# A change to a kernel

A Trainium2 kernel in raw Bass. Each change is traced through the code before it is run; then its result is given, and at the end why.

## The inputs

From the reference program:

~~~python
kernel_name = 'mk_vit_tower_d1_tok_img1024_r4_d50052'
~~~

The reference program's inputs, by name, type and shape:

~~~text
x: float32 [16, 256, 256, 1]
L0_tok_Wa: float32 [1024, 1]
L0_tok_ba: float32 [1]
L0_tok_Wd1: float32 [3072, 3]
L0_tok_bd1: float32 [3]
L0_tok_Wd2: float32 [12288, 3]
L0_tok_bd2: float32 [3]
L0_tok_Wd3: float32 [49152, 3]
L0_tok_bd3: float32 [3]
L0_attn_Wq: float32 [256, 256]
L0_attn_bq: float32 [256]
L0_attn_Wk: float32 [256, 256]
L0_attn_bk: float32 [256]
L0_attn_Wv: float32 [256, 256]
L0_attn_bv: float32 [256]
L0_ffn_w1: float32 [1024, 256]
L0_ffn_b1: float32 [1024]
L0_ffn_w2: float32 [256, 1024]
L0_ffn_b2: float32 [256]
~~~

## The kernel

This version passes the check below. Parts that the changes do not touch are left out, as marked.

~~~python
from contextlib import ExitStack
import concourse.bass as bass
from concourse import mybir
ALU = mybir.AluOpType
ACT = mybir.ActivationFunctionType
AX_X = mybir.AxisListType.X
F32 = mybir.dt.float32
BF16 = mybir.dt.bfloat16
FP16 = mybir.dt.float16
FP8 = mybir.dt.float8e4
I32 = mybir.dt.int32
P = 128
IMAGES = 16
PAIRS = IMAGES // 2
TOK = 256
E = 256
HEADS = 16
HD = E // HEADS
W = 64
HID = 4 * E
EPS = 1e-5
BIG = 3.0e38
PARTS = ((0, 0), (0, 1), (0, 2), (1, 0), (1, 1), (2, 0))
KROWS = HD * len(PARTS)
VW = HD + 1
XC = 8 * 128
D1, D2, D3, DA = 0, 768, 960, 1008
OFF = dict(load_h=-6, ln1_stats=-4, ln1_rstd=-3, ln1_norm=-2, n1_hi=-2, n1_lo=-1, tr1=0, qt=1, q_rest=3, q_mid=4,
           q_low=5, put_q=6, kt=3, k_rest=5, k_mid=6, k_low=7, put_k=8, get0=8, get1=12, sa=12, v=12, v_again=13, max0=16, mt0=18,
           max1=20, mt1=22, load_res=22, sb=20, pv=21, ae0=25, ae1=29, res=30, ln2_stats=31, ln2_rstd=32, ln2_norm=33,
           n2_hi=34, n2_lo=35, tr2=36, up0=37, up1=38, up2=39, up3=40, down=42, out_add=45, store=46)
TOFF = dict(x_load=-28, wave_cols=-23, wave_rows=-22, wave_2=-21, wave_3=-20, dot0=-21, dot1=-21, dot2=-18, dots_2=-18,
            dots_3=-17, sums=-17, logits=-16, expo=-15, gates=-15, scale_deep=-14, scale_1=-13, merge_3=-13, merge_2=-12,
            merge_lo=-11, merge_hi=-10, merge_even=-9, merge_odd=-8, h_store=-7)
FIRST_SLOT = min(TOFF.values())
FIRST_ROUND, LAST_ROUND = 3, 6
LAST_SLOT = 8 * (IMAGES - 1) + max(OFF.values())
W_GROUPS = (dict(max=-8, sum=-7, scale=-7, split=-6, matrices=(0, 3)),
            dict(max=20, sum=22, scale=22, split=24, matrices=(3, 4)))
WARM_UP = {20: 12}
W2_SLOT = 27
GENERAL = ((0, 0, "up3", 0), (0, 1, "tr1", 1), (1, 1, "qt", 0), (2, 0, "down", 1), (3, 0, "kt", 0), (4, 0, "tr2", 1),
           (4, 1, "v", 0), (5, 0, "up0", 1), (6, 0, "up1", 0), (7, 0, "up2", 1))
BANK = {name: bank for _, _, name, bank in GENERAL}
HI_LO = ((0, 0), (0, 1), (1, 0))
N_SCALE = 2.0 ** 11
W_TOP = 2.0 ** 14
W_LEAST = 2.0 ** -100
class Image:
    def __init__(self, r, c):
        self.r, self.c = r, c
        self.par = c % 2
        self.static = isinstance(r, int)
    def count(self, per, add=0):
        k = per * self.c + add
        return k if self.static else self.r * (2 * per) + k
    def half(self, per, add=0):
        k = per * (self.c // 2) + add
        return k if self.static else self.r * per + k
    def past(self, n):
        return not self.static or self.c >= n
    def back(self, n):
        return Image(self.r, self.c - n)
class Slot:
    def __init__(self, r, s):
        self.r, self.s = r, s
        self.static = isinstance(r, int)
    def image(self, off):
        c, rest = divmod(self.s - off, 8)
        if rest or (self.static and not 0 <= c < IMAGES):
            return None
        return Image(self.r, c)
    def stage(self, name):
        return self.image(OFF[name])
    def heads(self, name):
        for j in range(8):
            i = self.image(OFF[name] + j)
            if i is not None:
                yield i, j
    def pair(self, name):
        k, rest = divmod(self.s - TOFF[name], 16)
        if rest or (self.static and not 0 <= k < PAIRS):
            return None
        return Pair(self.r, k)
class Pair:
    def __init__(self, r, k):
        self.r, self.k = r, k
        self.static = isinstance(r, int)
    def count(self, per, add=0):
        k = per * self.k + add
        return k if self.static else self.r * per + k
    def index(self):
        return self.k if self.static else self.r + self.k
    def past(self, n):
        return not self.static or self.k >= n
def run_slots(engine, body):
    for s in range(FIRST_SLOT, 16 * FIRST_ROUND):
        body(Slot(0, s))
    with engine.Fori(FIRST_ROUND, LAST_ROUND) as r:
        for s in range(16):
            body(Slot(r, s))
    for s in range(16 * LAST_ROUND, LAST_SLOT + 1):
        body(Slot(0, s))
def build(nc, x, wqkv, w1, w2, wtok, small, rows, consts, bf16_ones, out):
    h_dram = nc.dram_tensor("h_dram", [IMAGES, TOK, E], F32, kind="Internal").ap()
    qk_dram = nc.dram_tensor("qk_dram", [2, 2, 3, E, TOK], BF16, kind="Internal").ap()
    with ExitStack() as ctx:
        def sb(name, shape, dt=F32):
            return ctx.enter_context(nc.sbuf_tensor(name, shape, dt))
        def ps(name, shape):
            return ctx.enter_context(nc.psum_tensor(name, shape, F32))
        def sem(name):
            return ctx.enter_context(nc.semaphore(name))
        wqkv_sb = sb("wqkv_sb", [P, 3, 2, E])
        w1_sb = sb("w1_sb", [P, 2, HID])
        wqkv_16 = sb("wqkv_16", [P, 2, 3, 2, E], FP16)
# ... lines 117 to 123 left out
        w2_q = sb("w2_q", [P, HID // P, E], FP8)
        wtok_sb = sb("wtok_sb", [P, 3 * DA + 16])
        small_sb = sb("small_sb", [P, 16])
        rows_sb = sb("rows_sb", [P, 2 * E + 10])
        consts_sb = sb("consts_sb", [P, 2 * P + 20])
        b2_q = sb("b2_q", [P, E], FP16)
        ident_bf = sb("ident_bf", [P, P], BF16)
        ident_16 = sb("ident_16", [P, P], FP16)
        minus_half = sb("minus_half", [P, 2])
        n_scale = sb("n_scale", [P, 2])
        eps = sb("eps", [P, 2])
        ident = consts_sb[:, 0:P]
        same_image = consts_sb[:, P:2 * P]
        logit_scale = consts_sb[:, 2 * P:2 * P + 10]
        gate_scale = consts_sb[:, 2 * P + 10:2 * P + 20]
        bq, bk, b1 = small_sb[:, 0:2], small_sb[:, 2:4], small_sb[:, 4:12]
        phantoms, floor = small_sb[:, 12:14], small_sb[:, 14:16]
        bv, b2, logit_bias = rows_sb[:, 0:E], rows_sb[:, E:2 * E], rows_sb[:, 2 * E:2 * E + 10]
        xb = sb("xb", [P, 8, P])
        low = sb("low", [P, 8, W])
        high = sb("high", [P, 8, W])
        merged = sb("merged", [P, 8, P])
        det = sb("det", [P, DA + 16])
        apx1 = sb("apx1", [P, 4, W])
        apx2 = sb("apx2", [P, 2, W // 2])
        dot_junk = sb("dot_junk", [P, 3 * DA + 16])
        dots = sb("dots", [P, 10])
        logit = sb("logit", [P, 10])
        logit_max = sb("logit_max", [P, 3])
        expo = sb("expo", [P, 10])
        gate_den = sb("gate_den", [P, 4])
        gate = sb("gate", [P, 10])
        apx3 = det[:, DA:DA + 16].rearrange("p (a b) -> p a b", a=1)
        def bands(at, rows_):
            n = rows_ * 16 * rows_
            return [det[:, at + b * n:at + (b + 1) * n].rearrange("p (a b) -> p a b", a=rows_) for b in range(3)]
        det1, det2, det3 = bands(D1, 4), bands(D2, 2), bands(D3, 1)
        h1 = sb("h1", [P, 2, 2, E])
        stats = sb("stats", [P, 2, 6])
        mean_var = sb("mean_var", [P, 2, 2])
        var_eps = sb("var_eps", [P, 2])
        rstd = sb("rstd", [P, 2])
        n1 = sb("n1", [P, 2, E])
        n1_16 = sb("n1_16", [P, 2, 2, E], FP16)
        n1t = sb("n1t", [P, 2, 2, 2, 6 * W], FP16)
        parts = [sb(f"parts_{t}", [P, 3, 2, TOK], BF16) for t in "qk"]
        rest = [sb(f"rest_{t}", [P, 2, TOK]) for t in "qk"]
        stack = [sb(f"stack_{t}", [KROWS + 1, 2, HEADS, TOK], BF16) for t in "qk"]
        vals = sb("vals", [P, 2, HEADS, 4 * VW])
        maxes = sb("maxes", [P, 2, 2, HEADS])
        neg_max = sb("neg_max", [P, 2, 2, HEADS], BF16)
        ghost_in = sb("ghost_in", [P, 2, 2, HEADS])
        ghost = sb("ghost", [P, 2, 2, HEADS])
        neg_max_row = sb("neg_max_row", [8, 2, TOK], BF16)
        probs = sb("probs", [P, 4, 320])
        den = sb("den", [P, 2, 8])
        rden = sb("rden", [P, 2, 8])
        att = sb("att", [P, 2, E])
        res = sb("res", [P, 2, 2, E])
        h2 = sb("h2", [P, 2, 2, E])
        stats2 = sb("stats2", [P, 2, 6])
        mean_var2 = sb("mean_var2", [P, 2, 2])
        var_eps2 = sb("var_eps2", [P, 2])
        rstd2 = sb("rstd2", [P, 2])
        n2 = sb("n2", [P, 2, E])
        n2_16 = sb("n2_16", [P, 2, 2, E], FP16)
        n2t = sb("n2t", [P, 2, 2, TOK], FP16)
        hid_q = sb("hid_q", [P, HID // P, TOK], FP8)
        mlp_q = sb("mlp_q", [P, 2, E], FP16)
        final = sb("final", [P, 2, E])
        ps_a = ps("ps_a", [P, 2, 512])
        ps_b = ps("ps_b", [P, 2, 512])
        ps_o = ps("ps_o", [P, 2, 512])
        ps_g = ps("ps_g", [P, 2, 512])
        row_ps = [ps_o[:, g, 384:512].bitcast(BF16)[0:8, :] for g in range(2)]
        w_sum_ps = ps_g[:, BANK["up1"], 0:4]
        sums_ps = ps_g[:, BANK["up3"], 0:10]
        w_in = sem("w_in")
        tok_w_in = sem("tok_w_in")
        const_in = sem("const_in")
        x_in = sem("x_in")
        h_stored = sem("h_stored")
        h1_in = [sem(f"h1_in{k}") for k in range(2)]
        res_in = [sem(f"res_in{k}") for k in range(2)]
        qk_put = [sem(f"qk_put{k}") for k in range(2)]
        qk_got = [[sem(f"qk_got{g}{k}") for k in range(2)] for g in range(2)]
        row_in = [[sem(f"row_in{g}{k}") for k in range(2)] for g in range(2)]
        stored = sem("stored")
        S = {n: sem(n) for n in (
            "vals_set", "w_ready", "w_abs_in", "w_sum_done", "w_scale_in", "w_hi", "w_lo",
            "cols_split", "waved", "waved_deep", "dotted", "sums_done", "logits_in", "logits_ok", "expo_done", "scaled", "scaled_deep", "merged",
            "stats1", "rstd1_ready", "n1_ready", "tr1_done", "n1t_ready", "qt_done", "kt_done",
            "q_full", "k_full", "q_high", "k_high", "n1_hi", "n1_lo", "n2_hi", "n2_lo", "scale1", "scale2", "q_rest", "k_rest", "q_mid", "k_mid", "q_low", "k_low",
            "v_done", "vals_in", "vals_ready", "sa_done", "max_done", "neg_max_ready", "mt_done", "row_ready", "ghost_ready",
            "sb_done", "exp_done", "pv_done", "att_half", "h2_ready", "stats2_ready", "rstd2_ready", "n2_ready",
            "tr2_done", "n2t_ready", "up_done", "relu_done", "down_done", "mlp_ready", "final_ready", "pool_step", "eps1", "eps2")}
        emptied = {"tr1": ("n1t_ready", 1, 0), "qt": ("q_full", 1, 0), "kt": ("k_full", 1, 0), "v": ("vals_in", 1, 0),
                   "tr2": ("n2t_ready", 1, 0),
                   "up0": ("relu_done", 4, 0), "up1": ("relu_done", 4, 1), "up2": ("relu_done", 4, 2),
                   "up3": ("relu_done", 4, 3), "down": ("mlp_ready", 1, 0)}
        def wait_bank(pe, slot, stage):
            bank = BANK[stage]
            order = [(s, n) for s, _, n, b in GENERAL if b == bank]
            at = [n for _, n in order].index(stage)
            for back in range(1, 60):
                turn, k = divmod(at - back, len(order))
                s8, name = order[k]
                when = slot.s - slot.s % 8 + 8 * turn + s8
                if slot.static and not 0 <= (when - OFF[name]) // 8 < IMAGES:
                    continue
                sem_name, per, add = emptied[name]
                pe.wait_ge(S[sem_name], Slot(slot.r, when).stage(name).count(per, add + 1))
                return
        def wait_all(engine, *waits):
            ready = [(semaphore, value if isinstance(value, int) else engine.to_reg(value)) for semaphore, value in waits]
            for semaphore, value in ready:
                engine.wait_ge(semaphore, value)
        def wavelet(engine, TT, slot, mine):
            def split_rows(lo, hi, dets, apx):
                TT(apx, lo[:, 0::2, :], lo[:, 1::2, :], ALU.add)
                TT(dets[0], lo[:, 0::2, :], lo[:, 1::2, :], ALU.subtract)
                TT(dets[1], hi[:, 0::2, :], hi[:, 1::2, :], ALU.add)
                return TT(dets[2], hi[:, 0::2, :], hi[:, 1::2, :], ALU.subtract)
            def split_cols(src, lo, hi):
                TT(lo, src[:, :, 0::2], src[:, :, 1::2], ALU.add)
                return TT(hi, src[:, :, 0::2], src[:, :, 1::2], ALU.subtract)
            def merge_rows(a, b, dst):
                TT(dst[:, 0::2, :], a, b, ALU.add)
                TT(dst[:, 1::2, :], a, b, ALU.subtract)
            def merge_cols(lo, hi, dst, op, odd):
                TT(dst[:, :, odd::2], lo, hi, op)
            lo2, hi2 = low[:, 0:4, 0:32], high[:, 0:4, 0:32]
            lo3, hi3 = low[:, 0:2, 0:16], high[:, 0:2, 0:16]
            if (p := slot.pair("wave_cols")) is not None and mine(p):
                engine.wait_ge(x_in, p.count(16, 16))
                if p.past(1):
                    engine.wait_ge(S["merged"], p.count(1))
                split_cols(xb[:], low[:], high[:]).then_inc(S["cols_split"], 1)
            if (p := slot.pair("wave_rows")) is not None and mine(p):
                engine.wait_ge(S["cols_split"], p.count(1, 1))
                split_rows(low[:], high[:], det1, apx1[:])
                engine.drain().then_inc(S["waved"], 1)
            if (p := slot.pair("wave_2")) is not None and mine(p):
                split_cols(apx1[:], lo2, hi2)
                engine.drain()
                split_rows(lo2, hi2, det2, apx2[:])
                engine.drain()
            if (p := slot.pair("wave_3")) is not None and mine(p):
                split_cols(apx2[:], lo3, hi3)
                engine.drain()
                split_rows(lo3, hi3, det3, apx3)
                engine.drain().then_inc(S["waved_deep"], 1)
            if (p := slot.pair("merge_3")) is not None and mine(p):
                engine.wait_ge(S["scaled_deep"], p.count(1, 1))
                merge_rows(apx3, det3[0], lo3)
# ... lines 279 to 282 left out
                engine.drain()
            if (p := slot.pair("merge_2")) is not None and mine(p):
                merge_rows(apx2[:], det2[0], lo2)
                merge_rows(det2[1], det2[2], hi2)
# ... lines 287 to 289 left out
                engine.drain()
            if (p := slot.pair("merge_lo")) is not None and mine(p):
                engine.wait_ge(S["scaled"], p.count(1, 1))
                merge_rows(apx1[:], det1[0], low)
            if (p := slot.pair("merge_hi")) is not None and mine(p):
                merge_rows(det1[1], det1[2], high)
                engine.drain()
            if (p := slot.pair("merge_even")) is not None and mine(p):
                if p.past(1):
                    engine.wait_ge(h_stored, p.count(64))
                merge_cols(low[:], high[:], merged, ALU.add, 0)
            if (p := slot.pair("merge_odd")) is not None and mine(p):
                merge_cols(low[:], high[:], merged, ALU.subtract, 1)
                engine.drain().then_inc(S["merged"], 1)
        with nc.Block() as block:
            @block.sync
            def _(sp):
                def load_tokens(dst, image, semaphore):
                    src = h_dram[image.c if image.static else image.r * 2 + image.c]
                    sp.dma_start(dst, src.rearrange("(b p) e -> p b e", p=P)).then_inc(semaphore, 16)
                def weights():
                    sp.dma_start(wtok_sb[:], wtok).then_inc(tok_w_in, 16)
                    sp.dma_start(consts_sb[:], consts).then_inc(const_in, 16)
                    sp.dma_start(small_sb[:], small).then_inc(w_in, 16)
                    sp.dma_start(rows_sb[:], rows).then_inc(const_in, 16)
                    sp.dma_start(wqkv_sb[:], wqkv).then_inc(w_in, 16)
                    for k in range(2):
                        sp.dma_start(stack[1][KROWS:KROWS + 1, k].rearrange("p h t -> p (h t)").bitcast(F32),
                                     bf16_ones[k:k + 1, :]).then_inc(w_in, 16)
                    sp.dma_start(w1_sb[:], w1).then_inc(w_in, 16)
                    sp.dma_start(w2_raw[:], w2).then_inc(w_in, 16)
                def body(slot):
# ... lines 322 to 361 left out
                    if (i := slot.stage("store")) is not None:
                        sp.wait_ge(S["final_ready"], i.count(1, 1))
                        dst = out[i.c if i.static else i.r * 2 + i.c]
                        sp.dma_start(dst, final[:]).then_inc(stored, 16)
                    if (p := slot.pair("x_load")) is not None:
                        if p.past(1):
                            sp.wait_ge(S["cols_split"], p.count(1))
                        sp.dma_start(xb[:], x[p.index()].rearrange("p (a b) -> p a b", a=8)).then_inc(x_in, 16)
                        if p.static and p.k == 0:
                            weights()
                run_slots(sp, body)
# ... lines 373 to 377 left out
            def _(pool):
# ... lines 379 to 382 left out
                def inverse_std(mv, ve, rs, chain, chain2, i, done):
                    nc.gpsimd.tensor_tensor(ve[:], mv[:, :, 1], eps[:], ALU.add).then_inc(chain, 1)
                    pool.wait_ge(chain, i.count(1, 1))
                    nc.gpsimd.tensor_tensor(ve[:], ve[:], minus_half[:], ALU.pow).then_inc(chain2, 1)
                    pool.wait_ge(chain2, i.count(1, 1))
                    nc.gpsimd.tensor_tensor(rs[:], ve[:], n_scale[:], ALU.mult).then_inc(done, 1)
                def body(slot):
# ... lines 390 to 394 left out
                    if (i := slot.stage("ln2_rstd")) is not None:
# ... lines 396 to 398 left out
                        inverse_std(mean_var2, var_eps2, rstd2, S["eps2"], S["scale2"], i, S["rstd2_ready"])
                    for t, name in enumerate("qk"):
                        if (i := slot.stage(f"{name}_low")) is not None:
                            pool.wait_ge(S[f"{name}_mid"], i.count(1, 1))
# ... lines 403 to 414 left out
                    if (i := slot.stage("out_add")) is not None:
# ... lines 416 to 418 left out
                        nc.gpsimd.tensor_tensor(final[:], mlp_q[:], h2[:, i.par], ALU.add).then_inc(S["final_ready"], 1)
                    wavelet(pool, nc.gpsimd.tensor_tensor, slot, lambda p: not (p.static and p.k == 0))
                run_slots(pool, body)
            @block.scalar
            def _(act):
                def body(slot):
                    def wait_up():
                        for n in range(4):
                            if (i := slot.stage(f"up{n}")) is not None:
                                act.wait_ge(S["up_done"], i.count(4, n + 1))
                                if n == 0 and i.past(1):
                                    act.wait_ge(S["down_done"], i.count(1))
                    if (p := slot.pair("expo")) is not None:
                        act.wait_ge(S["logits_ok"], p.count(1, 1))
                        nc.scalar.activation(expo[:], logit[:], ACT.Exp).then_inc(S["expo_done"], 1)
                    def row_out(g):
                        if (i := slot.stage(f"mt{g}")) is not None:
                            act.wait_ge(S["mt_done"], i.count(2, g + 1))
                            if i.past(1):
                                act.wait_ge(row_in[g][1 - i.par], i.back(1).half(16, 16))
                            nc.scalar.activation(neg_max_row[:, g, :], row_ps[g], ACT.Copy).then_inc(S["row_ready"], 1)
                    def qk_out(t):
                        bias = (bq, bk)[t]
                        name = "qk"[t]
                        if (i := slot.stage(f"{name}t")) is not None:
# ... lines 444 to 447 left out
                            for e in range(2):
                                last = nc.scalar.activation(rest[t][:, e, :], ps_g[:, BANK[f"{name}t"], e * TOK:(e + 1) * TOK],
                                                            ACT.Identity, bias=bias[:, e:e + 1],
                                                            scale=w_scale[:, 4 + t:5 + t])
                            last.then_inc(S[f"{name}_full"], 1)
                            act.wait_ge(S[f"{name}_full"], i.count(1, 1))
                            nc.scalar.activation(parts[t][:, 0], rest[t][:], ACT.Copy).then_inc(S[f"{name}_high"], 1)
                    def exponential(k):
                        for i, j in slot.heads("sb"):
                            h = 2 * j + k
                            act.wait_ge(S["sb_done"], i.count(HEADS, h + 1))
                            if i.past(1) or h >= 4:
                                act.wait_ge(S["pv_done"], i.count(HEADS, h - 3))
                            nc.scalar.activation(probs[:, h % 4, :], ps_b[:, h % 2, 0:320], ACT.Exp).then_inc(S["exp_done"], 1)
# ... lines 462 to 464 left out
                    if (i := slot.stage("tr2")) is not None:
                        act.wait_ge(S["tr2_done"], i.count(1, 1))
                        if i.past(1):
                            act.wait_ge(S["up_done"], i.count(4))
                        src = ps_g[:, BANK["tr2"], :].bitcast(FP16).rearrange("p (s e t) -> p s e t", s=2, e=2)
                        nc.scalar.activation(n2t[:], src, ACT.Copy).then_inc(S["n2t_ready"], 1)
                    wait_up()
                    exponential(1)
                    for n, bank in enumerate(BANK[f"up{k}"] for k in range(4)):
                        if (i := slot.stage(f"up{n}")) is not None:
                            for k in range(2):
                                f = 2 * n + k
                                last = nc.scalar.activation(hid_q[:, f, :], ps_g[:, bank, k * TOK:(k + 1) * TOK], ACT.Relu,
                                                            bias=b1[:, f:f + 1], scale=w_scale[:, 7:8], saturate=False)
                            last.then_inc(S["relu_done"], 1)
                    if (i := slot.stage("tr1")) is not None:
                        act.wait_ge(S["tr1_done"], i.count(1, 1))
                        if i.past(2):
                            act.wait_ge(S["v_done"], i.count(1, -1))
                        src = ps_g[:, BANK["tr1"], :].bitcast(FP16).rearrange("p (s e t) -> p s e t", s=2, e=2)
                        nc.scalar.activation(n1t[:, i.par, :, :, 0:TOK], src, ACT.Copy)
                        nc.scalar.activation(n1t[:, i.par, :, :, TOK:5 * W], src[:, :, :, 2 * W:3 * W],
                                             ACT.Copy).then_inc(S["n1t_ready"], 1)
                    qk_out(0)
                    qk_out(1)
                    for t, name in enumerate("qk"):
                        if (i := slot.stage(f"{name}_mid")) is not None:
                            act.wait_ge(S[f"{name}_rest"], i.count(1, 1))
# ... lines 493 to 502 left out
                    for n, src, dst in ((1, n1, n1_16), (2, n2, n2_16)):
                        if (i := slot.stage(f"n{n}_hi")) is not None:
# ... lines 505 to 507 left out
                            nc.scalar.activation(dst[:, 0], src[:], ACT.Copy).then_inc(S[f"n{n}_hi"], 1)
                    for n, group in enumerate(W_GROUPS):
                        if slot.static and slot.s == group["split"]:
                            act.wait_ge(S["w_scale_in"], n + 1)
                            for m in range(*group["matrices"]):
                                whole, split = (wqkv_sb[:, m], wqkv_16[:, 0, m]) if m < 3 else (w1_sb[:], w1_16[:, 0])
                                last = nc.scalar.activation(split, whole, ACT.Copy, scale=w_scale[:, m:m + 1])
                            last.then_inc(S["w_hi"], 1)
                run_slots(act, body)
            @block.vector
            def _(dve):
                V = nc.vector
                def weights_max(n, m0, m1):
                    if n == 0:
                        dve.wait_ge(w_in, 96)
                        V.memset(w_abs[:], 0.0)
                        V.memset(ones[:], 1.0)
                        V.tensor_copy(ident_bf[:], ident)
                        V.tensor_copy(ident_16[:], ident)
                        dve.drain()
                    flat = wqkv_sb[:].rearrange("p m k e -> p m (k e)") if n == 0 else w1_sb[:].rearrange("p k e -> p (k e)")
                    V.tensor_reduce(w_abs[:, m0:m1], flat, AX_X, ALU.max, apply_absolute_value=True)
                    dve.drain().then_inc(S["w_abs_in"], 1)
                def weights_scale(n, m0, m1):
                    dve.wait_ge(S["w_sum_done"], n + 1)
                    V.tensor_scalar(w_sum[:, m0:m1], w_sum_ps[:, m0:m1], W_LEAST, None, ALU.max)
                    dve.drain()
                    V.tensor_scalar(w_sum[:, m0:m1].bitcast(I32), w_sum[:, m0:m1].bitcast(I32), 0x7F800000, None,
# ... lines 536 to 541 left out
                    if n == 0:
                        V.tensor_scalar(w_scale[:, 4:5], w_scale[:, 4:5], float(HD) ** -0.5, None, ALU.mult)
                        V.tensor_scalar(bq, bq, float(HD) ** -0.5, None, ALU.mult)
                    dve.drain().then_inc(S["w_scale_in"], 1)
                def weights_lo(n, m0, m1):
                    dve.wait_ge(S["w_hi"], n + 1)
                    for m in range(m0, m1):
                        whole, hi, lo = ((wqkv_sb[:, m], wqkv_16[:, 0, m], wqkv_16[:, 1, m]) if m < 3 else
                                         (w1_sb[:], w1_16[:, 0], w1_16[:, 1]))
                        V.scalar_tensor_tensor(out=lo, in0=whole, scalar=w_scale[:, m:m + 1], in1=hi,
                                               op0=ALU.mult, op1=ALU.subtract)
                    dve.drain().then_inc(S["w_ready"], 1)
                def second_weights():
                    V.tensor_copy(w2_q[:], w2_raw[:], saturate=False)
                    V.tensor_copy(b2_q[:], b2)
                    dve.drain().then_inc(S["w_ready"], 1)
# ... lines 558 to 565 left out
                def body(slot):
                    wavelet(dve, V.tensor_tensor, slot, lambda p: p.static and p.k == 0)
                    def maximum(k):
                        for i, j in slot.heads("sa"):
                            h = 2 * j + k
                            dve.wait_ge(S["sa_done"], i.count(HEADS, h + 1))
                            V.tensor_reduce(maxes[:, i.par, :, h], ps_a[:, h % 2, 0:384].rearrange("p (b k) -> p b k", b=2),
                                            AX_X, ALU.max).then_inc(S["max_done"], 1)
                    maximum(0)
                    if (i := slot.stage("ln1_stats")) is not None:
# ... lines 576 to 589 left out
                    for o in range(3):
                        if (p := slot.pair(f"dot{o}")) is not None:
                            if o == 0:
                                if p.static and p.k == 0:
                                    dve.wait_ge(tok_w_in, 16)
                                dve.wait_ge(S["waved"], p.count(1, 1))
# ... lines 596 to 612 left out
                    if (p := slot.pair("logits")) is not None:
# ... lines 614 to 616 left out
                        l3 = logit[:, 0:9].rearrange("p (l o) -> p l o", l=3)
                        V.tensor_reduce(logit_max[:], l3, AX_X, ALU.max)
                        V.tensor_scalar(logit[:, 9:10], logit[:, 9:10], -1.0, None, ALU.mult)
                        dve.drain()
# ... lines 621 to 645 left out
                    for g in range(2):
                        if (i := slot.stage(f"max{g}")) is not None:
                            hs = slice(8 * g, 8 * g + 8)
                            dve.wait_ge(S["max_done"], i.count(HEADS, 8 * g + 8))
                            if g == 0 and i.past(2):
                                dve.wait_ge(S["mt_done"], i.count(2, -2))
                            for b in range(2):
                                V.tensor_scalar(neg_max[:, i.par, b, hs], maxes[:, i.par, b, hs], floor[:, b:b + 1], -1.0,
                                                ALU.max, ALU.mult)
                            dve.drain()
                            V.tensor_scalar(ghost_in[:, i.par, :, hs], neg_max[:, i.par, :, hs], 0.0, None,
                                            ALU.min).then_inc(S["neg_max_ready"], 1)
                    for g in range(2):
                        if (i := slot.stage(f"ae{g}")) is not None:
                            dve.wait_ge(S["pv_done"], i.count(HEADS, 8 * g + 8))
                            dve.wait_ge(S["ghost_ready"], i.count(1, 1))
                            if g == 0 and i.past(1):
                                dve.wait_ge(S["h2_ready"], i.count(1))
                            o = ps_o[:, g, 0:8 * 2 * VW].rearrange("p (h b d) -> p b h d", h=8, b=2)
# ... lines 665 to 690 left out
                    if (i := slot.stage("down")) is not None:
# ... lines 692 to 694 left out
                        for b in range(2):
                            last = V.tensor_tensor(mlp_q[:, b], ps_g[:, BANK["down"], b * E:(b + 1) * E], b2_q[:], ALU.add)
                        last.then_inc(S["mlp_ready"], 1)
                    maximum(1)
                    for t, name in enumerate("qk"):
                        if (i := slot.stage(f"{name}_rest")) is not None:
                            dve.wait_ge(S[f"{name}_high"], i.count(1, 1))
                            V.tensor_tensor(rest[t][:], rest[t][:], parts[t][:, 0], ALU.subtract).then_inc(S[f"{name}_rest"], 1)
                    if (i := slot.stage("v")) is not None:
                        dve.wait_ge(S["v_done"], i.count(1, 1))
                        if i.past(2):
                            dve.wait_ge(S["pv_done"], i.count(HEADS, -HEADS))
                        for b in range(2):
                            last = V.scalar_tensor_tensor(
                                out=vals[:, i.par, :, b * VW:b * VW + HD],
                                in0=ps_g[:, BANK["v"], b * E:(b + 1) * E].rearrange("p (h d) -> p h d", d=HD),
                                scalar=w_scale[:, 6:7], in1=bv.rearrange("p (h d) -> p h d", d=HD), op0=ALU.mult, op1=ALU.add)
                        last.then_inc(S["vals_in"], 1)
                    if (p := slot.pair("sums")) is not None:
                        dve.wait_ge(S["sums_done"], p.count(1, 1))
                        if p.static and p.k == 0:
                            dve.wait_ge(const_in, 32)
                        V.tensor_tensor(logit[:], sums_ps, logit_scale, ALU.mult).then_inc(S["logits_in"], 1)
                    if slot.static:
                        for n, group in enumerate(W_GROUPS):
                            for when, step in (("max", weights_max), ("scale", weights_scale), ("split", weights_lo)):
                                if slot.s == group[when]:
                                    step(n, *group["matrices"])
                        if slot.s == W2_SLOT:
                            second_weights()
                run_slots(dve, body)
            @block.tensor
            def _(pe):
                mm = nc.tensor.matmul
                def general(stage):
                    return ps_g[:, BANK[stage], :]
                def transposes(src, dst):
                    dst = dst.bitcast(FP16).rearrange("p (s e b t) -> p s e b t", s=2, e=2, b=2)
                    for part in range(2):
                        for e in range(2):
                            for b in range(2):
                                last = nc.tensor.transpose(dst[:, part, e, b, :], src[:, part, b, e * P:(e + 1) * P], ident_16[:])
                    return last
                def product(dst, weights, tokens):
                    for n, (a, b) in enumerate(HI_LO):
                        for k in range(2):
                            last = mm(dst, weights(a, k), tokens(b, k), start=(n + k == 0), stop=(n == len(HI_LO) - 1 and k == 1))
                    return last
                def scores_by_query(i, h):
                    q, k, dst = stack[0][0:KROWS, i.par, h, :], stack[1][0:KROWS, i.par, h, :], ps_a[:, h % 2, :]
                    mm(dst[:, 0:128], q[:, 0:128], k[:, 0:128], start=True, stop=True)
                    mm(dst[W:P, 128:192], q[:, 64:128], k[:, 128:192], start=True, stop=True)
                    mm(dst[:, 192:320], q[:, 128:256], k[:, 128:256], start=True, stop=True)
                    mm(dst[W:P, 320:384], q[:, 192:256], k[:, 64:128], start=True, stop=True).then_inc(S["sa_done"], 1)
                def scores_by_key(i, h):
                    q, k, dst = stack[0][:, i.par, h, :], stack[1][:, i.par, h, :], ps_b[:, h % 2, :]
                    mm(dst[:, 0:128], k[:, 0:128], q[:, 0:128], start=True, stop=True)
                    mm(dst[:, 128:256], k[:, 128:256], q[:, 128:256], start=True, stop=True)
                    mm(dst[0:W, 256:320], k[:, 128:192], q[:, 64:128], start=True, stop=True)
                    mm(dst[W:P, 256:320], k[:, 64:128], q[:, 192:256], start=True, stop=True).then_inc(S["sb_done"], 1)
                def attend(i, h):
                    pr, v = probs[:, h % 4, :], vals[:, i.par, h, :]
                    dst = ps_o[:, h // 8, (h % 8) * 2 * VW:(h % 8 + 1) * 2 * VW]
                    mm(dst[:, 0:VW], pr[:, 0:128], v[:, 0:VW], start=(h % 8 == 0), stop=False, skip_group_check=True)
                    mm(dst[:, VW:2 * VW], pr[:, 128:256], v[:, VW:2 * VW], start=False, stop=False, skip_group_check=True)
                    mm(dst[W:P, :], pr[:, 256:320], v[:, 2 * VW:4 * VW], start=False, stop=True,
                       skip_group_check=True).then_inc(S["pv_done"], 1)
                def body(slot):
                    if slot.static and slot.s in WARM_UP:
                        for n in range(WARM_UP[slot.s]):
                            mm(ps_b[:, 1, :], ident_16[:], wqkv_16[:, 0, n % 3].rearrange("p k e -> p (k e)"), start=True, stop=True)
                    for n, group in enumerate(W_GROUPS):
                        if slot.static and slot.s == group["sum"]:
                            pe.wait_ge(S["w_abs_in"], n + 1)
                            if n == 1:
                                wait_bank(pe, slot, "up1")
                            mm(w_sum_ps, ones[:], w_abs[:], start=True, stop=True).then_inc(S["w_sum_done"], 1)
                        if slot.static and slot.s == group["split"] + 1:
                            pe.wait_ge(S["w_scale_in"], n + 1)
                    def heads(j8):
                        for i, j in slot.heads("sb"):
                            h = 2 * j + j8
                            if h % 8 == 0:
                                pe.wait_ge(row_in[h // 8][i.par], i.half(16, 16))
                            if i.past(1) or h >= 2:
                                pe.wait_ge(S["exp_done"], i.count(HEADS, h - 1))
                            if not i.past(2) and h == 0:
                                pe.wait_ge(w_in, 96)
                            scores_by_key(i, h)
                        for i, j in slot.heads("sa"):
                            h = 2 * j + j8
                            if h % 8 == 0:
                                pe.wait_ge(qk_got[h // 8][i.par], i.half(96, 96))
                            if i.past(1) or h >= 2:
                                pe.wait_ge(S["max_done"], i.count(HEADS, h - 1))
                            else:
                                pe.wait_ge(S["vals_set"], 1)
                            scores_by_query(i, h)
                        for i, j in slot.heads("pv"):
                            h = 2 * j + j8
                            if h == 0:
                                pe.wait_ge(S["vals_ready"], i.count(1, 1))
                            if h % 8 == 0:
                                pe.wait_ge(S["row_ready"], i.count(2, h // 8 + 1))
                            pe.wait_ge(S["exp_done"], i.count(HEADS, h + 1))
                            attend(i, h)
                    def wait_down():
                        if (i := slot.stage("down")) is not None:
                            pe.wait_ge(S["relu_done"], i.count(4, 4))
                            wait_bank(pe, slot, "down")
                    wait_down()
                    heads(0)
                    for g in range(2):
                        if (i := slot.stage(f"mt{g}")) is not None:
                            pe.wait_ge(S["neg_max_ready"], i.count(2, g + 1))
                            if i.past(1):
                                pe.wait_ge(S["att_half"], i.count(2, g - 1))
                            for b in range(2):
                                last = nc.tensor.transpose(row_ps[g][:, b * P:(b + 1) * P],
                                                           neg_max[:, i.par, b, 8 * g:8 * g + 8], ident_bf[:])
                            last.then_inc(S["mt_done"], 1)
                    if (p := Slot(slot.r, slot.s - 1).pair("sums")) is not None:
                        pe.wait_ge(S["logits_in"], p.count(1, 1))
                    stages = [(place, name) for s8, place, name, _ in GENERAL if (slot.s - s8) % 8 == 0]
                    if stages[0][0] == 1:
                        heads(1)
                    for n, (place, name) in enumerate(stages):
                        if n == 1:
                            heads(1)
                        i = slot.stage(name)
                        if i is None:
                            continue
                        g = general(name)
                        if name == "tr1":
                            pe.wait_ge(S["n1_lo"], i.count(1, 1))
                            wait_bank(pe, slot, name)
                            if not i.past(1):
                                pe.wait_ge(S["w_ready"], 1)
                            transposes(n1_16, g).then_inc(S["tr1_done"], 1)
                        elif name in ("qt", "kt"):
                            t = "qk".index(name[0])
                            pe.wait_ge(S["n1t_ready"], i.count(1, 1))
                            wait_bank(pe, slot, name)
                            for e in range(2):
                                dst = g[:, e * TOK:(e + 1) * TOK]
                                if t == 0:
                                    def tokens(part, k):
                                        return n1t[:, i.par, part, k, 0:TOK]
                                else:
                                    dst = dst.rearrange("p (b t) -> p b t", b=2)
                                    def tokens(part, k):
                                        return n1t[:, i.par, part, k, :].rearrange("p (a t) -> p a t", a=2)[:, :, 0:P]
                                last = product(dst, lambda part, k: wqkv_16[:, part, t, k, e * P:(e + 1) * P], tokens)
                            last.then_inc(S[f"{name}_done"], 1)
                        elif name == "v":
                            wait_bank(pe, slot, name)
                            for b, at in ((0, 0), (1, 3 * W)):
                                last = product(g[:, b * E:(b + 1) * E], lambda part, k: n1t[:, i.par, part, k, at:at + P],
                                               lambda part, k: wqkv_16[:, part, 2, k, :])
                            last.then_inc(S["v_done"], 1)
                        elif name == "tr2":
                            pe.wait_ge(S["n2_lo"], i.count(1, 1))
                            if not i.past(1):
                                pe.wait_ge(S["w_ready"], 3)
                            wait_bank(pe, slot, name)
                            transposes(n2_16, g).then_inc(S["tr2_done"], 1)
                        elif name in ("up0", "up1", "up2", "up3"):
                            n = int(name[2])
                            pe.wait_ge(S["n2t_ready"], i.count(1, 1))
                            wait_bank(pe, slot, name)
                            for f in (2 * n, 2 * n + 1):
                                last = product(g[:, (f % 2) * TOK:(f % 2 + 1) * TOK],
                                               lambda part, k: w1_16[:, part, k, f * P:(f + 1) * P],
                                               lambda part, k: n2t[:, part, k, :])
                            last.then_inc(S["up_done"], 1)
                        else:
                            for b in range(2):
                                for f in range(HID // P):
                                    last = mm(g[:, b * E:(b + 1) * E], hid_q[:, f, b * P:(b + 1) * P], w2_q[:, f, :],
                                              start=(f == 0), stop=(f == HID // P - 1))
                            last.then_inc(S["down_done"], 1)
                    if len(stages) == 1 and stages[0][0] == 0:
                        heads(1)
                    if (p := slot.pair("sums")) is not None:
                        if p.static and p.k == 0:
                            pe.wait_ge(const_in, 32)
                        pe.wait_ge(S["dotted"], p.count(1, 1))
                        wait_bank(pe, Slot(slot.r, slot.s + 1), "up3")
                        mm(sums_ps, same_image, dots[:], start=True, stop=True).then_inc(S["sums_done"], 1)
                run_slots(pe, body)
def kernel(x, L0_tok_Wa, L0_tok_ba, L0_tok_Wd1, L0_tok_bd1, L0_tok_Wd2, L0_tok_bd2, L0_tok_Wd3, L0_tok_bd3,
           L0_attn_Wq, L0_attn_bq, L0_attn_Wk, L0_attn_bk, L0_attn_Wv, L0_attn_bv,
           L0_ffn_w1, L0_ffn_b1, L0_ffn_w2, L0_ffn_b2):
    import numpy as np
    import concourse.bacc as bacc
    from concourse.bass_utils import run_bass_kernel_spmd
    def a(v):
        return np.asarray(v)
    strips = np.concatenate([np.arange(0, 16), np.arange(24, 32), np.arange(16, 24)])
    pixels = a(x).reshape(PAIRS, 2, 32, 8, 2, P)[:, :, strips].transpose(0, 1, 4, 2, 3, 5).reshape(PAIRS, P, XC)
    def band_weights(wd, rows_):
        w = a(wd).reshape(3, 32, rows_, 2, 16 * rows_, 3)[:, strips].transpose(5, 3, 1, 0, 2, 4)
        return w.reshape(3, 64, 3 * 16 * rows_ * rows_)
# ... lines 898 to 902 left out
    def k_major(w):
        return a(w).T.reshape(-1, P, w.shape[0]).transpose(1, 0, 2)
    def by_partition(v):
        return a(v).reshape(-1, P).T
    def on_all(v):
        return np.broadcast_to(a(v)[None], (P, v.shape[0]))
    def feature_major(w):
        return a(w).reshape(2, 8, HD, -1).transpose(0, 2, 1, 3).reshape(a(w).shape)
# ... lines 911 to 922 left out
    bf16_ones = np.full((2, HEADS * TOK // 2), 0x3F803F80, np.uint32).view(np.float32)
    host = dict(x=pixels, wqkv=wqkv, w1=k_major(L0_ffn_w1), w2=k_major(L0_ffn_w2), wtok=wtok, small=small, rows=rows,
                consts=consts, bf16_ones=bf16_ones)
    host = {k: np.ascontiguousarray(v) for k, v in host.items()}
    nc = bacc.Bacc("TRN2", target_bir_lowering=False, num_devices=1)
    aps = {k: nc.dram_tensor(k, v.shape, mybir.dt.from_np(v.dtype), kind="ExternalInput").ap() for k, v in host.items()}
    out = nc.dram_tensor("out", [IMAGES, P, 2, E], F32, kind="ExternalOutput").ap()
# ... lines 930 to 934 left out
~~~

## The check

Each version is built for the chip and then run in the instruction-level simulator with its race detector on. The run must end, and the outputs must be finite and agree with the reference within bounds. A version can fail by a data race, a semaphore race, a deadlock, NaN or inf, wrong values, a read of memory that it has not written, or a refusal by the build. The simulator fills memory that was never written with NaN and refuses most reads of bytes that still belong to an earlier tile. The race detector takes semaphore waits and drains, with what follows from them, as order. Queue order serves between TensorE's matmuls and transposes, except in the row-tile case below; on another engine it does not order a compute instruction's write after an earlier compute instruction's read, whatever the distance. It also counts as data races, when nothing orders them, two engines on one PSUM bank and 32-partition quadrant, reads included; two matmuls from different row tiles of one tiling mode into one bank and quadrant; and two Pool instructions in which different Q7 cores both read or both write the same 16 partitions, the cores being counted from each operand's start partition. A wait on an engine's compute instruction covers its earlier compute instructions. Most reads of SBUF or PSUM bytes last written under another tensor's name are refused, padding included.

## Change 1, to the kernel above

~~~diff
--- before.py
+++ after.py
@@ -36,9 +36,9 @@
 FIRST_ROUND, LAST_ROUND = 3, 6
 LAST_SLOT = 8 * (IMAGES - 1) + max(OFF.values())
 W_GROUPS = (dict(max=-8, sum=-7, scale=-7, split=-6, matrices=(0, 3)),
-            dict(max=20, sum=22, scale=22, split=24, matrices=(3, 4)))
+            dict(max=22, sum=24, scale=24, split=26, matrices=(3, 4)))
 WARM_UP = {20: 12}
-W2_SLOT = 27
+W2_SLOT = 30
 GENERAL = ((0, 0, "up3", 0), (0, 1, "tr1", 1), (1, 1, "qt", 0), (2, 0, "down", 1), (3, 0, "kt", 0), (4, 0, "tr2", 1),
            (4, 1, "v", 0), (5, 0, "up0", 1), (6, 0, "up1", 0), (7, 0, "up2", 1))
 BANK = {name: bank for _, _, name, bank in GENERAL}
@@ -196,7 +196,7 @@
         ps_o = ps("ps_o", [P, 2, 512])
         ps_g = ps("ps_g", [P, 2, 512])
         row_ps = [ps_o[:, g, 384:512].bitcast(BF16)[0:8, :] for g in range(2)]
-        w_sum_ps = ps_g[:, BANK["up1"], 0:4]
+        w_sum_ps = ps_g[:, BANK["up3"], 0:4]
         sums_ps = ps_g[:, BANK["up3"], 0:10]
         w_in = sem("w_in")
         tok_w_in = sem("tok_w_in")
@@ -767,10 +767,8 @@
                         if slot.static and slot.s == group["sum"]:
                             pe.wait_ge(S["w_abs_in"], n + 1)
                             if n == 1:
-                                wait_bank(pe, slot, "up1")
+                                wait_bank(pe, slot, "up3")
                             mm(w_sum_ps, ones[:], w_abs[:], start=True, stop=True).then_inc(S["w_sum_done"], 1)
-                        if slot.static and slot.s == group["split"] + 1:
-                            pe.wait_ge(S["w_scale_in"], n + 1)
                     def heads(j8):
                         for i, j in slot.heads("sb"):
                             h = 2 * j + j8
@@ -813,6 +811,9 @@
                                 last = nc.tensor.transpose(row_ps[g][:, b * P:(b + 1) * P],
                                                            neg_max[:, i.par, b, 8 * g:8 * g + 8], ident_bf[:])
                             last.then_inc(S["mt_done"], 1)
+                    for n, group in enumerate(W_GROUPS):
+                        if slot.static and slot.s == group["scale"] + 1:
+                            pe.wait_ge(S["w_scale_in"], n + 1)
                     if (p := Slot(slot.r, slot.s - 1).pair("sums")) is not None:
                         pe.wait_ge(S["logits_in"], p.count(1, 1))
                     stages = [(place, name) for s8, place, name, _ in GENERAL if (slot.s - s8) % 8 == 0]
~~~

### Trace

1. Hunks in the diff's order.
 - W_GROUPS[1]: max 20→22, sum and scale 22→24, split 24→26. W2_SLOT 27→30. Touches `w_abs`, `w_sum`, `w_scale`, `w1_16`, `w2_q`, `b2_q`.
 - `w_sum_ps` named through BANK["up3"] instead of BANK["up1"], columns 0:4 of `ps_g`.
 - PE: `wait_bank(pe, slot, "up3")` before the second weight-sum matmul.
 - PE: the `w_scale_in` wait leaves the body's start at slot split+1.
 - PE: it returns after `heads(0)` and the mt transposes, at slot scale+1, before the general stages.

2. Does `w_sum_ps` move? GENERAL has `(0, 0, "up3", 0)` and `(6, 0, "up1", 0)`. Both banks are 0, so bytes, bank and tensor name stay as they were. It still shares columns with `sums_ps`.

3. Which wait does `wait_bank` now give at slot 24? Bank 0 order is up3(0), qt(1), kt(3), v(4), up1(6). With at=0, back=1 gives turn -1, up1, when=22; (22-38)//8=-2, skipped. back=2 gives v, when=20; (20-12)//8=1, valid. The wait is `vals_in` ≥ 2, raised by DVE's last read of v for image 1 in slot 20. kt for image 2 (slot 19) was read by ACT, and v's own `wait_bank` at slot 20 required `k_full` ≥ 3. The matmul therefore follows all earlier bank 0 readers. sums for pair 2 was at slot 15, and PE waited for `logits_in` in slot 16.

4. Can another bank 0 write come between the matmul and DVE's read in `weights_scale`? In slot 24 the stages are up3 (24-40 negative, none) and tr1 (bank 1). sums falls at -17+16k: 15, 31, so not at 24. The next writer is qt at slot 25, image 3. Its `wait_bank` only reaches v at 20, so it does not protect the read. The moved line does: slot.s == 24+1, `pe.wait_ge(S["w_scale_in"], 2)` stands before `stages` and before the qt product. `heads(0)` and the mt transposes ahead of it touch `ps_a`, `ps_b`, `ps_o` only. The drain before the increment covers DVE's reads. Closed there.

5. Group 0: max -8, sum -7, scale -7, wait now in slot -6 instead of -5. The previous bank 0 use is sums for pair 0 at slot -17, with `logits_in` ≥ 1 awaited in slot -16. The next is sums for pair 1 at slot -1, after the wait in -6. The qt of image 0 is at slot 1. Order holds.

6. Could the waits form a cycle? PE at slot 24 start needs `w_abs_in` ≥ 2, raised at the tail of DVE slot 22, whose printed waits are on PE work of slot 22 or earlier. DVE's tail in slot 24 needs `w_sum_done` ≥ 2, issued by PE at the start of slot 24. PE in slot 25 needs `w_scale_in` ≥ 2 from DVE's tail in slot 24; `maximum(1)` there needs `sa_done` from PE slot 24. No edge points forward to PE slot 25. The omitted DVE lines keep their places in the body.

7. Split at slot 26: the ACT tail waits `w_scale_in` ≥ 2 and raises `w_hi` to 2; the DVE tail waits `w_hi` ≥ 2. Could ACT's slot 26 need something behind DVE's wait? n1_hi for image 3 falls here (-2+28 is not a multiple, but -2+8*3=22 and -2+8*4=30 are). So slot 26 holds no n1_hi at all, and the image number just named is wrong.
 
8. Correcting step 7: slot 26 has s8=2; OFF values congruent to 2 are few in ACT's printed code: mt0=18 (image 1), down=42 (none yet), and the head stages. `row_out(0)` needs `mt_done`, which needs `neg_max_ready` from DVE slot 24. Exponentials need `sb_done`, which PE produces from earlier `exp_done`. PE's sa heads need `max_done`, raised by `maximum(1)` ahead of the weights tail. No cycle.

9. Do consumers still find the weights? `w_ready` counts: 1 at -6, 2 at 26, 3 at 30, all on DVE in order, each after a drain. PE's readers of `w1_16` and `w2_q` start after tr2 at slot 36: `if not i.past(1): pe.wait_ge(S["w_ready"], 3)`. up0 is 37, down 42. DVE reads `b2_q` in slot 42, after its own drain. ACT reads `w_scale[:, 7:8]` at 37; its wait on `w_scale_in` ≥ 2 in slot 26 comes first. How column 7 is computed is left out, unchanged.

10. `w_abs` column 3 is rewritten at slot 22 while PE's first read of `w_abs` was at -7: DVE waited for `w_sum_done` ≥ 1 at -7. `w2_raw` is loaded under `w_in` ≥ 96, six DMAs of 16, awaited at -8. Its allocation line is omitted; the printed lines give no later writer of it. WARM_UP at 20 reads `wqkv_16` and writes `ps_b`, unaffected.

11. Weighing: no fault was met. The riskiest new access is DVE's read of bank 0 in slot 24 against qt's write in slot 25, closed by the moved `w_scale_in` wait. The forecast is a run that ends with right values.

Verdict before the run: it passes the check (chance of passing: 93 in 100).

### Result

The version passed the check.

## Why change 1 passed

A near version deadlocked:

~~~text
DeadlockException: Deadlock detected!
simulate(): machine quiescent with 12 timeline(s) still parked — deadlock:
  Core 0: PE waits for DVE, DVE waits for PE.
  The program has branches, so an instruction said to be still to come may never run.
  Core 0: PE is stuck at I-4629 (Matmult, kernel.py:771): vals_in (Sem162) is 2 and must be >= 3. DVE I-3059 (TensorScalarPtr, kernel.py:708) would add 1, but comes 50 instructions after I-2993, where DVE is stuck; 9 more instructions would add to it.
[cut]
~~~

From that version to this one:

~~~diff
--- before.py
+++ after.py
@@ -197,5 +197,5 @@
         ps_g = ps("ps_g", [P, 2, 512])
         row_ps = [ps_o[:, g, 384:512].bitcast(BF16)[0:8, :] for g in range(2)]
-        w_sum_ps = ps_g[:, BANK["up1"], 0:4]
+        w_sum_ps = ps_g[:, BANK["up3"], 0:4]
         sums_ps = ps_g[:, BANK["up3"], 0:10]
         w_in = sem("w_in")
@@ -768,5 +768,5 @@
                             pe.wait_ge(S["w_abs_in"], n + 1)
                             if n == 1:
-                                wait_bank(pe, slot, "up1")
+                                wait_bank(pe, slot, "up3")
                             mm(w_sum_ps, ones[:], w_abs[:], start=True, stop=True).then_inc(S["w_sum_done"], 1)
                     def heads(j8):
~~~

The weight-sum matmul moves to slot 24, and `wait_bank` takes its place in the bank's order from the stage name. Named "up3" (slot residue 0), it steps back past up1 at slot 22, where no image exists yet, to v at slot 20, image 1. That gives `vals_in` ≥ 2, already met by earlier work.

The near version kept "up1" (residue 6) in slot 24. One step back is v at 24+4 = 28, image 2, so `vals_in` ≥ 3. PE issues that v product only in slot 28, behind this matmul. The message shows exactly this: `vals_in` is 2 and must be ≥ 3, and DVE's adding instruction lies 50 past the one where DVE is stuck. DVE's blocked instruction is likely the one with the `sa_done` wait in `maximum(0)` of slot 24; the message does not name it. In the older kernel the same name in slot 22 gave v at slot 20.

The `w_sum_ps` hunk is inert, since both names mean bank 0. The other risk, qt of image 3 overwriting the sums in slot 25, is closed by `pe.wait_ge(S["w_scale_in"], n + 1)` ahead of the general stages. The deciding rule, that a wait must not need work queued behind it on its own engine, follows from the code and the message.

The trace in hindsight. Step 3 decided it: its recount gives v at slot 20 and `vals_in` ≥ 2. It did not work out what "up1" would have asked in slot 24, namely 3. Step 4 rightly closes the overwrite by qt in slot 25.

Step 7 is false in "n1_hi for image 3 falls here": -2+24 = 22, and slot 26 has no n1_hi. The step itself retracts this, and nothing rested on it. Step 8's list is also wrong: ACT's printed code has no `down` stage, and the list leaves out `n2_hi` at offset 34, which has residue 2 and is handled there. At slot 26 `n2_hi` has no image yet, so the conclusion stands.

The doubt about a cycle in steps 6 to 8 is settled in the simulator by the pass. Step 9 left the computation of `w_scale` column 7 to unprinted lines, and step 10 left the allocation of `w2_raw` there; the run met no fault in either. Nothing is shown by a run on a chip.

To carry over. When a one-off matmul in a shared PSUM bank moves to another slot, recompute the wait that a helper derives from the stage name given to it. Check that the awaited work is issued before that wait on the same engine, even where two names mean the same bank.
